# Ordering of the shared variance scratch tile in the GpSimd layer-norm step of the expert phase, with a clean-up of setup semaphores

A Trainium2 kernel in raw Bass, reviewed for correctness before it was run.

## The reference

~~~python
import numpy as np
import jax
import jax.numpy as jnp
def _softmax(x, axis=-1):
    return jax.nn.softmax(x, axis=axis)
def _gelu(x):
    return jax.nn.gelu(x, approximate=True)
def _silu(x):
    return jax.nn.silu(x)
def _sigmoid(x):
    return jax.nn.sigmoid(x)
def _layernorm(x, axis=-1, eps=1e-05):
    m = jnp.mean(x, axis=axis, keepdims=True)
    v = jnp.var(x, axis=axis, keepdims=True)
    return (x - m) / jnp.sqrt(v + eps)
def _scatter_add(tgt, idx, src, axis=0):
    return tgt.at[idx].add(src)
def _segment_sum(src, seg, n):
    return jax.ops.segment_sum(src, seg, n)
kernel_name = 'mk_macaron_d1_jaxref_r4_68d7b1'
def setup_inputs(seed: int=0):
    np.random.seed(seed)
    _w = jnp.asarray
    def _L0_attn_setup():
        import jax, jax.numpy as jnp
        import numpy as np
        import math
        D_MODEL, D_C, D_R, NH = (256, 128, 32, 16)
        HD = D_MODEL // NH
        B, T = (2, 512)
        def _rope_tables(T, d_R):
            inv_freq = 1.0 / 10000.0 ** (jnp.arange(0, d_R, 2, dtype=jnp.float32) / d_R)
            t = jnp.arange(T, dtype=jnp.float32)
            freqs = jnp.outer(t, inv_freq)
            return (jnp.cos(freqs), jnp.sin(freqs))
        def _rotary_apply(x, cos, sin):
            d = x.shape[-1]
            x1, x2 = (x[..., :d // 2], x[..., d // 2:])
            return jnp.concatenate([x1 * cos - x2 * sin, x2 * cos + x1 * sin], axis=-1)
        key = jax.random.key(seed)
        ks = jax.random.split(key, 8)
        s = lambda fan_in: 1.0 / math.sqrt(fan_in)
        return {'x': jax.random.normal(ks[0], (B, T, D_MODEL), jnp.float32), 'W_kv_down': jax.random.normal(ks[1], (D_MODEL, D_C), jnp.float32) * s(D_MODEL), 'W_k_up': jax.random.normal(ks[2], (D_C, D_MODEL), jnp.float32) * s(D_C), 'W_v_up': jax.random.normal(ks[3], (D_C, D_MODEL), jnp.float32) * s(D_C), 'W_q': jax.random.normal(ks[4], (D_MODEL, D_MODEL), jnp.float32) * s(D_MODEL), 'W_q_rope': jax.random.normal(ks[5], (D_MODEL, D_R), jnp.float32) * s(D_MODEL), 'W_k_rope': jax.random.normal(ks[6], (D_C, D_R), jnp.float32) * s(D_C), 'W_o': jax.random.normal(ks[7], (D_MODEL, D_MODEL), jnp.float32) * s(D_MODEL)}
    _L0_attn_in = _L0_attn_setup()
    def _L0_ffn_setup():
        import jax, jax.numpy as jnp
        import numpy as np
        B, S, D, E = (4, 1024, 256, 8)
        key = jax.random.key(seed)
        k1, k2, k3, k4, k5 = jax.random.split(key, 5)
        scale = 1.0 / np.sqrt(D)
        return {'x': jax.random.normal(k1, (B, S, D), dtype=jnp.float32), 'Wg': jax.random.normal(k2, (D, D), dtype=jnp.float32) * scale, 'bg': jnp.zeros((D,), dtype=jnp.float32), 'We': jax.random.normal(k3, (E, D, D), dtype=jnp.float32) * scale, 'be': jnp.zeros((E, D), dtype=jnp.float32)}
    _L0_ffn_in = _L0_ffn_setup()
    _d = {'L0_attn_x': _L0_attn_in['x'], 'L0_attn_W_kv_down': _L0_attn_in['W_kv_down'], 'L0_attn_W_k_up': _L0_attn_in['W_k_up'], 'L0_attn_W_v_up': _L0_attn_in['W_v_up'], 'L0_attn_W_q': _L0_attn_in['W_q'], 'L0_attn_W_q_rope': _L0_attn_in['W_q_rope'], 'L0_attn_W_k_rope': _L0_attn_in['W_k_rope'], 'L0_attn_W_o': _L0_attn_in['W_o'], 'L0_ffn_Wg': _L0_ffn_in['Wg'], 'L0_ffn_bg': _L0_ffn_in['bg'], 'L0_ffn_We': _L0_ffn_in['We'], 'L0_ffn_be': _L0_ffn_in['be']}
    _x0 = _d['L0_attn_x']
    _d['L0_attn_x'] = jax.random.normal(jax.random.fold_in(jax.random.key(seed), 1), (16, 512, 256), dtype=_x0.dtype)
    del _x0
    return _d
def reference(L0_attn_x, L0_attn_W_kv_down, L0_attn_W_k_up, L0_attn_W_v_up, L0_attn_W_q, L0_attn_W_q_rope, L0_attn_W_k_rope, L0_attn_W_o, L0_ffn_Wg, L0_ffn_bg, L0_ffn_We, L0_ffn_be):
    def _L0_attn_ref(x, W_kv_down, W_k_up, W_v_up, W_q, W_q_rope, W_k_rope, W_o):
        import jax, jax.numpy as jnp
        import numpy as np
        import math
        D_MODEL, D_C, D_R, NH = (256, 128, 32, 16)
        HD = D_MODEL // NH
        B, T = (2, 512)
        def _rope_tables(T, d_R):
            inv_freq = 1.0 / 10000.0 ** (jnp.arange(0, d_R, 2, dtype=jnp.float32) / d_R)
            t = jnp.arange(T, dtype=jnp.float32)
            freqs = jnp.outer(t, inv_freq)
            return (jnp.cos(freqs), jnp.sin(freqs))
        def _rotary_apply(x, cos, sin):
            d = x.shape[-1]
            x1, x2 = (x[..., :d // 2], x[..., d // 2:])
            return jnp.concatenate([x1 * cos - x2 * sin, x2 * cos + x1 * sin], axis=-1)
        Bb, Tt, _ = x.shape
        cos, sin = _rope_tables(Tt, D_R)
        cos = cos[None]
        sin = sin[None]
        c_kv = x @ W_kv_down
        k_rope = _rotary_apply(c_kv @ W_k_rope, cos, sin)
        k = (c_kv @ W_k_up).reshape(Bb, Tt, NH, HD)
        v = (c_kv @ W_v_up).reshape(Bb, Tt, NH, HD)
        q = (x @ W_q).reshape(Bb, Tt, NH, HD)
        q_rope = _rotary_apply(x @ W_q_rope, cos, sin)
        scale = math.sqrt(HD + D_R)
        scores = jnp.einsum('bqhd,bkhd->bhqk', q, k)
        scores = scores + jnp.einsum('bqr,bkr->bqk', q_rope, k_rope)[:, None]
        scores = scores / scale
        causal = jnp.triu(jnp.ones((Tt, Tt), dtype=bool), k=1)
        scores = jnp.where(causal[None, None], -jnp.inf, scores)
        w = jax.nn.softmax(scores, axis=-1)
        attn = jnp.einsum('bhqk,bkhd->bqhd', w, v).reshape(Bb, Tt, D_MODEL)
        return attn @ W_o
    def _L0_ffn_ref(x, Wg, bg, We, be):
        import jax, jax.numpy as jnp
        import numpy as np
        B, S, D, E = (4, 1024, 256, 8)
        probs = jax.nn.softmax(x @ Wg + bg, axis=-1)
        idx = jnp.argmax(probs, axis=-1)
        p = jnp.take_along_axis(probs, idx[..., None], axis=-1)[..., 0]
        e_idx = idx % We.shape[0]
        h = jax.nn.relu(jnp.einsum('bsd,edf->besf', x, We) + be[None, :, None, :])
        onehot = jax.nn.one_hot(e_idx, We.shape[0], dtype=x.dtype)
        out = jnp.einsum('besf,bse->bsf', h, onehot) * p[..., None]
        return out
    x = L0_attn_x
    x = x + 0.5 * _L0_ffn_ref(_layernorm(x, axis=-1), L0_ffn_Wg, L0_ffn_bg, L0_ffn_We, L0_ffn_be)
    x = x + _L0_attn_ref(_layernorm(x, axis=-1), L0_attn_W_kv_down, L0_attn_W_k_up, L0_attn_W_v_up, L0_attn_W_q, L0_attn_W_q_rope, L0_attn_W_k_rope, L0_attn_W_o)
    x = x + 0.5 * _L0_ffn_ref(_layernorm(x, axis=-1), L0_ffn_Wg, L0_ffn_bg, L0_ffn_We, L0_ffn_be)
    return x
_drawn_inputs = setup_inputs
def setup_inputs(seed=0):
    import zlib
    import numpy as np
    out = dict(_drawn_inputs(seed))
    spreads = {'L0_ffn_bg': (0.0, 0.8), 'L0_ffn_be': (0.0, 0.8)}
    factors = {}
    for name, (base, spread) in spreads.items():
        noise = np.random.default_rng([zlib.crc32(name.encode()), seed]).standard_normal(out[name].shape)
        drawn = base * np.exp(spread * noise) if base else spread * noise
        out[name] = jnp.asarray(drawn.astype(out[name].dtype))
    for name, factor in factors.items():
        out[name] = (out[name] * factor).astype(out[name].dtype)
    return out
~~~

## The kernel before

This version failed with a data race:

~~~text
RaceCondition: Single-core race (core 0)
WRITE(f1_veps) without proper synchronization with prior op READ(f1_veps) which is Pool instruction #16, but this WRITE is only synchronized with Pool instructions through #15.
Prior Instruction I-600 :  PL TensorTensor wait:S[f1_ln_eps]>=1 out=[dt.float32@f1_mv_set+1:[[32, 128], [2, 4]]] in=[dt.float32@f1_veps_set:[[4, 128], [1, 4]], dt.float32@f1_power_set:[[4, 128], [1, 4]]] op=AluOpType.pow  update:S[f1_ln_rstd]++1
Current Instruction I-603 :  PL TensorScalarPtr out=[dt.float32@f1_veps_set:[[4, 128], [1, 4]]] in=[dt.float32@f1_mv_set+9:[[32, 128], [2, 4]], 0.00001] op0=AluOpType.add reverse0=False op1=AluOpType.bypass reverse1=False apply_transpose=False is_tensor_scalar_addr=False is_scalar_tensor_tensor=False is_tensor_tensor_scan=False negate_second_output=False  update:S[f1_ln_eps]++1
~~~

Parts that the change does not touch are left out, as marked.

~~~python
from contextlib import ExitStack
import concourse.bass as bass
from concourse import mybir
from concourse.alu_op_type import AluOpType as ALU
F32 = mybir.dt.float32
F16 = mybir.dt.float16
BF16 = mybir.dt.bfloat16
I32 = mybir.dt.int32
U32 = mybir.dt.uint32
ACT = mybir.ActivationFunctionType
AX_X = mybir.AxisListType.X
P = 128
D = 256
DC = D // P
C = 128
R = 32
NH = 16
HD = D // NH
T = 512
TT = T // P
E = 8
EPS = 1e-5
GT = 4
GR = 4
RING = 8
ROW = D + 4
MASKED = -1e30
GH = 4
NG = NH // GH
HR = 2 * HD
KC = HR + 2 * R
ROW_MAX = KC
SCALE = float(HD + R) ** -0.5
def ffn_phase(nc, name, psum, const, x_in, x_out, routed, Wg, bg, We, be):
    tokens = x_in.shape[0]
    groups = tokens // (GT * P)
    xv = x_in.rearrange("(g t p) d -> g p t d", p=P, t=GT)
    region = (routed.shape[0] - P) // E
    spare = E * region
    HALF = RING // 2
    sorted_tiles = -(-(tokens // P + E - 1) // RING) * RING
    ctx = ExitStack()
    with ctx:
        def sb(n, shape, dt=F32):
            return ctx.enter_context(nc.sbuf_tensor(f"{name}_{n}", shape, dt))
        def sem(n, count=0):
            if count:
                return [ctx.enter_context(nc.semaphore(f"{name}_{n}{k}")) for k in range(count)]
            return ctx.enter_context(nc.semaphore(f"{name}_{n}"))
        wg = sb("wg", [P, DC, D])
        we = sb("we", [P, DC, E * D])
        beb = sb("beb", [P, E * D])
        bg_row = sb("bg_row", [1, D])
        bg_rest = sb("bg_rest", [1, 2, D])
        bg3 = sb("bg3", [1, 3, D], BF16)
        bg_rows = sb("bg_rows", [3, D], BF16)
        ones = sb("ones", [P, P], BF16)
        before = sb("before", [P, P], BF16)
        power = sb("power", [P, GT])
        ids = sb("ids", [P, E])
        zeros = sb("zeros", [P, ROW])
        x = sb("x", [P, GR, GT, D])
        rows = sb("rows", [P, GR, GT, ROW])
        stats = sb("stats", [P, 2, GT, 6])
        mv = sb("mv", [P, GR, GT, 2])
        veps = sb("veps", [P, GT])
        xn = sb("xn", [P, 2, GT, D])
        xT = sb("xT", [P, 2, DC, GT * P])
        top = sb("top", [P, 2, GT, 8])
        top_at = sb("top_at", [P, 2, GT, 8], U32)
        ntop = sb("ntop", [P, 2, GT])
        expert_i = sb("expert_i", [P, GT], U32)
        expert = sb("expert", [P, GT])
        onehot = sb("onehot", [P, 2, GT, E], BF16)
        junk = sb("junk", [P, GT, D])
        esum = sb("esum", [P, 2, GT])
        prob = sb("prob", [P, GT])
        token = sb("token", [P, GT])
        base = sb("base", [P, 2, E])
        rank = sb("rank", [P, GT, E])
        chosen = sb("chosen", [P, GT, E])
        row_f = sb("row_f", [P, GT])
        row_i = sb("row_i", [P, GR, GT], U32)
        N = sorted_tiles
        start_f = sb("start_f", [P, E])
        start_i = sb("start_i", [P, E], I32)
        count = sb("count", [P, E])
        tiles_i = sb("tiles_i", [P, E], I32)
        tiles_f = sb("tiles_f", [P, E])
        ends = sb("ends", [P, E])
        one8 = sb("one8", [P, E])
        tile_no = sb("tile_no", [P, N])
        past = sb("past", [P, N, E])
        past_tiles = sb("past_tiles", [P, N, E])
        owner = sb("owner", [P, N])
        first_tile = sb("first_tile", [P, N])
        local = sb("local", [P, N])
        is_owner = sb("is_owner", [P, N, E])
        owned = sb("owned", [P, N, E])
        owner_count = sb("owner_count", [P, N])
        at_f = sb("at_f", [P, N])
        at_i = sb("at_i", [P, N], I32)
        column_f = sb("column_f", [P, N])
        column_i = sb("column_i", [P, N], I32)
        lane = sb("lane", [P, 1])
        lane_no = sb("lane_no", [P, N])
        skip = sb("skip", [P, N])
        srow = sb("srow", [P, RING, ROW])
        sxn = sb("sxn", [P, HALF, D])
        sxT = sb("sxT", [P, HALF, DC, P])
        pre = sb("pre", [P, HALF, D])
        act_out = sb("act_out", [P, HALF, D])
        y = sb("y", [P, RING, D])
        to_i = sb("to_i", [P, RING], U32)
        xT_ps = psum[0:2]
        gate_ps = psum[2:6]
        rank_ps = psum[6:8]
        sxT_ps = psum[0:HALF]
        product_ps = psum[HALF:2 * HALF]
        w_loaded = sem("w_loaded")
        bg_loaded = sem("bg_loaded")
        we_loaded = sem("we_loaded")
        made = sem("made")
        power_set = sem("power_set")
        masks_made = sem("masks_made")
        bg_step = sem("bg_step")
        bg_ready = sem("bg_ready")
        bg_placed = sem("bg_placed")
        x_loaded = sem("x_loaded", GR)
        ln_stats = sem("ln_stats")
        ln_aggr = sem("ln_aggr")
        ln_eps = sem("ln_eps")
        ln_rstd = sem("ln_rstd")
        xn_ready = sem("xn_ready")
        xT_ps_ready = sem("xT_ps_ready")
        xT_ready = sem("xT_ready")
        gate_ready = sem("gate_ready")
        top_step = sem("top_step")
        top_ready = sem("top_ready")
        gate_read = sem("gate_read")
        exp_done = sem("exp_done")
        mark_step = sem("mark_step")
        route_step = sem("route_step")
        onehot_ready = sem("onehot_ready")
        rank_ready = sem("rank_ready")
        rows_ready = sem("rows_ready")
        scattered = sem("scattered", GR)
        x_copied = sem("x_copied")
        padded = sem("padded")
        plan_step = sem("plan_step")
        plan_ready = sem("plan_ready")
        srow_loaded = sem("srow_loaded", RING)
        sxn_ready = sem("sxn_ready")
        sxT_ps_ready = sem("sxT_ps_ready")
        sxT_ready = sem("sxT_ready")
        product_ready = sem("product_ready")
        pre_ready = sem("pre_ready")
        act_ready = sem("act_ready")
        y_ready = sem("y_ready")
        y_stored = sem("y_stored", RING)
        ROUTE_STEPS = 8
        MARK_STEPS = 2
        def at(i, k):
            return i + k // GR, k % GR
        def tile_at(i, k):
            return i + k // RING, k % RING
        def gate_steps(eng, step):
            turns = groups // GR
            for k in range(GR):
                step(0, k, True, False)
            with eng.Fori(1, turns - 1) as i:
                for k in range(GR):
                    step(i, k, False, False)
            for k in range(GR):
                step(turns - 1, k, False, True)
        def tile_steps(eng, step):
            turns = N // RING
            for k in range(RING):
                step(0, k, True, False)
            with eng.Fori(1, turns - 1) as i:
                for k in range(RING):
                    step(i, k, False, False)
            for k in range(RING):
                step(turns - 1, k, False, True)
        with nc.Block() as block:
            @block.sync
            def _(sp):
                sp.dma_start(bg_row[:], bg.rearrange("(o f) -> o f", o=1)).then_inc(bg_loaded, 16)
                for k in range(2):
                    sp.dma_start(x[:, k], xv[k]).then_inc(x_loaded[k], 16)
                sp.dma_start(wg[:], Wg.rearrange("(c p) f -> p c f", p=P)).then_inc(w_loaded, 16)
                sp.wait_ge(bg_ready, 1)
                for part in range(3):
                    sp.dma_start(bg_rows[part:part + 1, :], bg3[:, part, :]).then_inc(bg_placed, 16)
                for k in range(2, GR):
                    sp.dma_start(x[:, k], xv[k]).then_inc(x_loaded[k], 16)
                for c in range(DC):
                    sp.dma_start(we[:, c, :].rearrange("p (e f) -> p e f", e=E),
                                 We[:, c * P:(c + 1) * P, :].rearrange("e p f -> p e f")).then_inc(we_loaded, 16)
                sp.dma_start(beb[:], be.rearrange("e f -> (e f)").partition_broadcast(P)).then_inc(we_loaded, 16)
                sp.wait_ge(made, 2)
                sp.dma_start(routed[spare:spare + P, :], zeros[:]).then_inc(padded, 16)
                with sp.Fori(1, groups // GR) as i:
                    for k in range(GR):
                        sp.wait_ge(xn_ready, GR * (i - 1) + k + 1)
                        sp.nop(nofuse=True)
                        sp.wait_ge(x_copied, GR * (i - 1) + k + 1)
                        sp.nop(nofuse=True)
                        sp.dma_start(x[:, k], xv[GR * i + k]).then_inc(x_loaded[k], 16)
                sp.wait_ge(plan_ready, 1)
                for e in range(E):
                    row = sp.value_load(start_i[0:1, e:e + 1], min_val=0, max_val=spare - P)
                    sp.dma_start(routed[bass.ds(row, P), :], zeros[:]).then_inc(padded, 16)
                sp.wait_ge(padded, 16 * (E + 1))
                for k in range(GR):
                    sp.wait_ge(scattered[k], 16 * GT * (groups // GR))
                def load(j, k):
                    row = sp.value_load(at_i[0:1, bass.ds(j, 1)], min_val=0, max_val=spare)
                    sp.dma_start(srow[:, k, :], routed[bass.ds(row, P), :]).then_inc(srow_loaded[k], 16)
                sp.wait_ge(plan_ready, 2)
                for k in range(RING):
                    load(k, k)
                with sp.Fori(1, N // RING) as i:
                    for k in range(RING):
                        sp.wait_ge(y_ready, RING * (i - 1) + k + 1)
                        sp.nop(nofuse=True)
                        load(RING * i + k, k)
            @block.gpsimd
            def _(pool):
                nc.gpsimd.memset(power[:], -0.5).then_inc(power_set, 1)
                nc.gpsimd.memset(ones[:], 1.0)
                nc.gpsimd.memset(before[:], 1.0).then_inc(made, 1)
                pool.wait_ge(made, 1)
                nc.gpsimd.affine_select(out=before[:], in_=before[:], compare_op=ALU.is_gt, fill=0.0,
                                        base=0, pattern=[[1, P]], channel_multiplier=-1).then_inc(masks_made, 1)
                pool.wait_ge(power_set, 1)
                def deviation(i, k):
                    n = GR * i + k
                    pool.wait_ge(ln_aggr, n + 1)
                    pool.nop(nofuse=True)
                    nc.gpsimd.tensor_scalar(veps[:], mv[:, k, :, 1], EPS, None, ALU.add).then_inc(ln_eps, 1)
                    pool.wait_ge(ln_eps, n + 1)
                    nc.gpsimd.tensor_tensor(mv[:, k, :, 1], veps[:], power[:], ALU.pow).then_inc(ln_rstd, 1)
                def scatter(i, k):
                    n = GR * i + k
                    pool.wait_ge(x_copied, n + 1)
                    pool.nop(nofuse=True)
                    pool.wait_ge(rows_ready, n + 1)
                    pool.nop(nofuse=True)
                    for t in range(GT):
                        nc.gpsimd.indirect_dma_start(
                            out=routed, out_offset=bass.IndirectOffsetOnAxis(ap=row_i[:, k, t:t + 1], axis=0),
                            in_=rows[:, k, t, :], in_offset=None).then_inc(scattered[k], 16)
                def step(i, k, first, last):
                    if not (last and k >= GR - 2):
                        deviation(*at(i, k + 2))
                    if not (first and k == 0):
                        scatter(*at(i - 1, k + GR - 1))
                for k in range(2):
                    deviation(0, k)
                nc.gpsimd.memset(zeros[:], 0.0)
                nc.gpsimd.memset(one8[:], 1.0)
                nc.gpsimd.iota(ids[:], [[1, E]], base=0, channel_multiplier=0, allow_small_or_imprecise_dtypes=True)
                nc.gpsimd.iota(tile_no[:], [[1, N]], base=0, channel_multiplier=0, allow_small_or_imprecise_dtypes=True)
                nc.gpsimd.iota(lane[:], [[0, 1]], base=0, channel_multiplier=1, allow_small_or_imprecise_dtypes=True)
                nc.gpsimd.iota(token[:], [[P, GT]], base=0, channel_multiplier=1, allow_small_or_imprecise_dtypes=True)
                nc.gpsimd.iota(base[:, 0, :], [[region, E]], base=0, channel_multiplier=0,
                               allow_small_or_imprecise_dtypes=True)
                nc.gpsimd.iota(start_f[:], [[region, E]], base=0, channel_multiplier=0,
                               allow_small_or_imprecise_dtypes=True).then_inc(made, 1)
                gate_steps(pool, step)
                scatter(groups // GR - 1, GR - 1)
                def combine(i, k, first, last):
                    j = RING * i + k
                    pool.wait_ge(y_ready, j + 1)
                    pool.nop(nofuse=True)
                    nc.gpsimd.indirect_dma_start(
                        out=x_out, out_offset=bass.IndirectOffsetOnAxis(ap=to_i[:, k:k + 1], axis=0),
                        in_=y[:, k, :], in_offset=None, bounds_check=tokens - 1,
                        oob_is_err=False).then_inc(y_stored[k], 16)
                tile_steps(pool, combine)
                for k in range(RING):
                    pool.wait_ge(y_stored[k], 16 * (N // RING))
            @block.scalar
            def _(act):
                act.preload_act_table(ACT.Exp)
                def transposed(i, k, first):
                    n = GR * i + k
                    for c in range(DC):
                        act.wait_ge(xT_ps_ready, DC * n + c + 1)
                        if c == 0 and not (first and k < 2):
                            act.wait_ge(gate_ready, 2 * (n - 1))
                        nc.scalar.activation(xT[:, k % 2, c, :], xT_ps[c][:], ACT.Copy).then_inc(xT_ready, 1)
                def copy_x(i, k, first):
                    n = GR * i + k
                    act.wait_ge(x_loaded[k], 16 * (i + 1))
                    if not first:
                        act.wait_ge(scattered[k], 16 * GT * i)
                    nc.scalar.activation(rows[:, k, :, 0:D], x[:, k], ACT.Copy).then_inc(x_copied, 1)
                def exps(i, k, first):
                    n = GR * i + k
                    for h in range(2):
                        act.wait_ge(top_ready, 2 * n + h + 1)
                        for t in range(2 * h, 2 * h + 2):
                            if not (first and k == 0):
                                act.wait_ge(exp_done, GT * (n - 1) + t + 1)
                            if not (first and k < 2) and t == 0:
                                act.wait_ge(route_step, ROUTE_STEPS * (n - 2) + 1)
                            nc.scalar.activation(junk[:, t, :], gate_ps[2 * (k % 2) + h][:, (t % 2) * D:(t % 2 + 1) * D], ACT.Exp,
                                                 bias=ntop[:, k % 2, t:t + 1],
                                                 accum_out=esum[:, k % 2, t:t + 1]).then_inc(exp_done, 1)
                def step(i, k, first, last):
                    if not (last and k == GR - 1):
                        to = at(i, k + 1)
                        transposed(*to, first and k < GR - 1)
                    copy_x(i, k, first)
                    exps(i, k, first)
                transposed(0, 0, True)
                gate_steps(act, step)
                def expert_out(i, k, first):
                    j = RING * i + k
                    act.wait_ge(pre_ready, j + 1)
                    if not (first and k < HALF):
                        act.wait_ge(y_ready, j - HALF + 1)
                    nc.scalar.activation(act_out[:, k % HALF, :], pre[:, k % HALF, :], ACT.Relu,
                                         scale=srow[:, k, D + 2:D + 3]).then_inc(act_ready, 1)
                def tile_transposed(i, k, first):
                    j = RING * i + k
                    act.wait_ge(sxT_ps_ready, j + 1)
                    if not (first and k < HALF):
                        act.wait_ge(product_ready, j - HALF + 1)
                    nc.scalar.activation(sxT[:, k % HALF], sxT_ps[k % HALF][:, 0:DC * P].rearrange("p (c t) -> p c t", c=DC),
                                         ACT.Copy).then_inc(sxT_ready, 1)
                def tile_step(i, k, first, last):
                    if not (last and k == RING - 1):
                        tile_transposed(*tile_at(i, k + 1), first and k < RING - 1)
                    expert_out(i, k, first)
                tile_transposed(0, 0, True)
                tile_steps(act, tile_step)
            @block.vector
            def _(dve):
                dve.wait_ge(bg_loaded, 16)
                nc.vector.tensor_copy(bg3[:, 0, :], bg_row[:]).then_inc(bg_step, 1)
                dve.wait_ge(bg_step, 1)
                nc.vector.tensor_tensor(bg_rest[:, 0, :], bg_row[:], bg3[:, 0, :], ALU.subtract).then_inc(bg_step, 1)
                dve.wait_ge(bg_step, 2)
                nc.vector.tensor_copy(bg3[:, 1, :], bg_rest[:, 0, :]).then_inc(bg_step, 1)
                dve.wait_ge(bg_step, 3)
                nc.vector.tensor_tensor(bg_rest[:, 1, :], bg_rest[:, 0, :], bg3[:, 1, :], ALU.subtract).then_inc(bg_step, 1)
                dve.wait_ge(bg_step, 4)
                nc.vector.tensor_copy(bg3[:, 2, :], bg_rest[:, 1, :]).then_inc(bg_ready, 1)
                def statistics(i, k, first):
                    n = GR * i + k
                    dve.wait_ge(x_loaded[k], 16 * (i + 1))
                    if not (first and k < 2):
                        dve.wait_ge(ln_aggr, n - 1)
                    for t in range(GT):
                        last = nc.vector.bn_stats(stats[:, k % 2, t, :], x[:, k, t, :])
                    last.then_inc(ln_stats, 1)
                    dve.wait_ge(ln_stats, n + 1)
                    if not first:
                        dve.wait_ge(rows_ready, n - GR + 1)
                    dve.nop(nofuse=True)
                    for t in range(GT):
                        last = nc.vector.bn_aggr(mv[:, k, t, :], stats[:, k % 2, t, :])
                    last.then_inc(ln_aggr, 1)
                def normalise(i, k, first):
                    n = GR * i + k
                    dve.wait_ge(ln_rstd, n + 1)
                    if not (first and k < 2):
                        dve.wait_ge(xT_ps_ready, DC * (n - 1))
                    for t in range(GT):
                        last = nc.vector.tensor_scalar(xn[:, k % 2, t, :], x[:, k, t, :], mv[:, k, t, 0:1],
                                                       mv[:, k, t, 1:2], ALU.subtract, ALU.mult)
                    last.then_inc(xn_ready, 1)
                def tops(i, k, first):
                    n = GR * i + k
                    for h in range(2):
                        logits = gate_ps[2 * (k % 2) + h]
                        pair = slice(2 * h, 2 * h + 2)
                        dve.wait_ge(gate_ready, 2 * n + h + 1)
                        if h == 0 and not (first and k < 2):
                            dve.wait_ge(exp_done, GT * (n - 1))
                            dve.wait_ge(onehot_ready, n - 1)
                        dve.nop(nofuse=True)
                        for t in range(2 * h, 2 * h + 2):
                            last = nc.vector.max(top[:, k % 2, t, :], logits[:, (t % 2) * D:(t % 2 + 1) * D])
                        last.then_inc(top_step, 1)
                        dve.wait_ge(top_step, 2 * n + h + 1)
                        dve.nop(nofuse=True)
                        nc.vector.tensor_scalar(ntop[:, k % 2, pair], top[:, k % 2, pair, 0], -1.0, None, ALU.mult)
                        for t in range(2 * h, 2 * h + 2):
                            last = nc.vector.max_index(top_at[:, k % 2, t, :], top[:, k % 2, t, :],
                                                       logits[:, (t % 2) * D:(t % 2 + 1) * D])
                        last.then_inc(top_ready, 1)
                def mark(i, k, first):
                    n = GR * i + k
                    step = MARK_STEPS * n
                    if not (first and k == 0):
                        dve.wait_ge(onehot_ready, n)
                    dve.wait_ge(top_ready, 2 * n + 2)
                    nc.vector.tensor_scalar(expert_i[:], top_at[:, k % 2, :, 0], E - 1, None, ALU.bitwise_and).then_inc(mark_step, 1)
                    dve.wait_ge(mark_step, step + 1)
                    nc.vector.tensor_copy(expert[:], expert_i[:]).then_inc(mark_step, 1)
                    dve.wait_ge(mark_step, step + 2)
                    if not (first and k < 2):
                        dve.wait_ge(rows_ready, n - 1)
                    nc.vector.tensor_tensor(onehot[:, k % 2], ids[:].unsqueeze(1).broadcast_to([P, GT, E]),
                                            expert[:].unsqueeze(2).broadcast_to([P, GT, E]), ALU.is_equal).then_inc(onehot_ready, 1)
                def route(i, k, first):
                    n = GR * i + k
                    step = ROUTE_STEPS * n
                    if not (first and k == 0):
                        dve.wait_ge(rows_ready, n)
                    dve.wait_ge(exp_done, GT * (n + 1))
                    nc.vector.reciprocal(prob[:], esum[:, k % 2, :]).then_inc(route_step, 1)
                    dve.wait_ge(rank_ready, n + 1)
                    counted = rank_ps[k % 2]
                    nc.vector.tensor_tensor(rank[:], counted[:, 0:GT * E].rearrange("p (t e) -> p t e", t=GT),
                                            base[:, k % 2, :].unsqueeze(1).broadcast_to([P, GT, E]),
                                            ALU.add).then_inc(route_step, 1)
                    nc.vector.tensor_tensor(base[:, 1 - k % 2, :], counted[:, GT * E:GT * E + E], base[:, k % 2, :],
                                            ALU.add).then_inc(route_step, 1)
                    dve.wait_ge(route_step, step + 2)
                    nc.vector.tensor_tensor(chosen[:], rank[:], onehot[:, k % 2], ALU.mult).then_inc(route_step, 1)
                    nc.vector.tensor_scalar(rows[:, k, :, D + 2], prob[:], 0.5, None, ALU.mult).then_inc(route_step, 1)
                    nc.vector.tensor_copy(rows[:, k, :, D + 3], token[:]).then_inc(route_step, 1)
                    dve.wait_ge(route_step, step + 4)
                    nc.vector.tensor_reduce(row_f[:], chosen[:], AX_X, ALU.add).then_inc(route_step, 1)
                    nc.vector.tensor_copy(rows[:, k, :, D:D + 2], mv[:, k])
                    dve.wait_ge(route_step, step + 6)
                    nc.vector.tensor_scalar(token[:], token[:], float(GT * P), None, ALU.add).then_inc(route_step, 1)
                    dve.wait_ge(route_step, step + 7)
                    nc.vector.tensor_copy(row_i[:, k, :], row_f[:]).then_inc(rows_ready, 1)
                def step(i, k, first, last):
                    if not (last and k >= GR - 2):
                        statistics(*at(i, k + 2), first and k < GR - 2)
                    if not (last and k == GR - 1):
                        normalise(*at(i, k + 1), first and k < GR - 1)
                    tops(i, k, first)
                    if not first:
                        dve.wait_ge(scattered[k], 16 * GT * i)
                    mark(i, k, first)
                    if not (first and k == 0):
                        route(*at(i - 1, k + GR - 1), first)
                for k in range(2):
                    statistics(0, k, True)
                normalise(0, 0, True)
                dve.wait_ge(made, 2)
                gate_steps(dve, step)
                route(groups // GR - 1, GR - 1, False)
                dve.wait_ge(rows_ready, groups)
                nc.vector.tensor_tensor(count[:], base[:, 0, :], start_f[:], ALU.subtract).then_inc(plan_step, 1)
                nc.vector.tensor_copy(start_i[:], base[:, 0, :]).then_inc(plan_ready, 1)
                dve.wait_ge(plan_step, 1)
                nc.vector.tensor_scalar(tiles_f[:], count[:], float(P - 1), None, ALU.add).then_inc(plan_step, 1)
                dve.wait_ge(plan_step, 2)
                nc.vector.tensor_copy(tiles_i[:], tiles_f[:]).then_inc(plan_step, 1)
                dve.wait_ge(plan_step, 3)
                nc.vector.tensor_scalar(tiles_i[:], tiles_i[:], 7, None, ALU.arith_shift_right).then_inc(plan_step, 1)
# ... lines 461 to 604 left out
def attention_phase(nc, psum, const, x_in, x_out, W, rope_table, scratch):
    NB = x_in.shape[0] // T
# ... lines 607 to 609 left out
    with ctx:
        def sb(n, shape, dt=F32):
            return ctx.enter_context(nc.sbuf_tensor(f"at_{n}", shape, dt))
        def sem(n):
            return ctx.enter_context(nc.semaphore(f"at_{n}"))
# ... lines 615 to 627 left out
        veps = sb("veps", [P, TT])
        power = sb("power", [P, TT])
        rstd = sb("rstd", [P, TT])
        xn = sb("xn", [P, TT, D])
# ... lines 632 to 647 left out
        K_OFF = [0, T, T + 3 * P + P, T + 3 * P]
        K_N = [T - P * j for j in range(TT)]
# ... lines 650 to 655 left out
        SC = psum[0:3]
        MX = psum[3:5]
        O = psum[5]
        PJ = psum[6:8]
# ... lines 660 to 667 left out
        var_eps = sem("var_eps")
        ln_rstd = sem("ln_rstd")
        xn_ready = sem("xn_ready")
        pj_ready = [sem("pj_ready0"), sem("pj_ready1")]
# ... lines 672 to 688 left out
        U_XT, U_CKV, U_QR, U_KR, U_Q, U_K, U_V = (0, 1), 2, 3, 5, (4, 6), (7, 8), (9, 10)
        N_SC = 3 * NH
        N_MX = 12 * NG
        N_O = NG + 2
        N_PJ = (6, 5)
        N_ROT = 6
        N_WRITE = 5
        N_STACK = 6
        STEP_UNITS = {1: (0, 1), 2: (2,), 3: (3, 4), 4: (5, 6), 5: (7, 8)}
# ... lines 698 to 702 left out
        with nc.Block() as block:
# ... lines 704 to 797 left out
            def _(pool):
                nc.gpsimd.memset(power[:], -0.5).then_inc(var_eps, 1)
                nc.gpsimd.memset(maskq[:], 0.0)
                nc.gpsimd.memset(maskk[:], 0.0).then_inc(zeroed, 1)
# ... lines 802 to 806 left out
                def ln(b):
# ... lines 808 to 810 left out
                    pool.wait_ge(var_eps, b + 2)
                    nc.gpsimd.tensor_tensor(rstd[:], veps[:], power[:], ALU.pow).then_inc(ln_rstd, 1)
                def part_rotary(b, first):
                    if not first:
# ... lines 815 to 838 left out
            def _(dve):
# ... lines 840 to 849 left out
                def ln_apply(b, first):
                    dve.wait_ge(ln_rstd, b + 1)
                    if not first:
                        dve.wait_ge(pj_ready[1], pj(b - 1, U_XT[1])[1] + 1)
# ... lines 854 to 1172 left out
def build(nc, a, rope_table, out):
    N = a["x"].shape[0]
    x1 = nc.dram_tensor("x1", [N, D], F32, kind="Internal").ap()
    x2 = nc.dram_tensor("x2", [N, D], F32, kind="Internal").ap()
    routed = nc.dram_tensor("routed", [E * (N + P) + P, ROW], F32, kind="Internal").ap()
    scratch = {k: nc.dram_tensor(f"scratch_{k}", [N // T, D, 2, T], F16, kind="Internal").ap()
               for k in ("q", "k_hi", "k_lo")}
    scratch["nmax"] = nc.dram_tensor("scratch_nmax", [N // T, NG, GH * T], F16, kind="Internal").ap()
    with ExitStack() as ctx:
        psum = [ctx.enter_context(nc.psum_tensor(f"bank{i}", [P, 512], F32)) for i in range(8)]
        ident = ctx.enter_context(nc.sbuf_tensor("ident", [P, P], F32))
        identb = ctx.enter_context(nc.sbuf_tensor("identb", [P, P], BF16))
        made = ctx.enter_context(nc.semaphore("ident_made"))
# ... lines 1186 to 1199 left out
def rope_constants(np):
    inv = (np.float32(1.0) / np.power(np.float32(10000.0), np.arange(0, R, 2, dtype=np.float32) / np.float32(R))).astype(np.float32)
    angle = np.outer(inv, np.arange(T, dtype=np.float32)).astype(np.float32)
    cos, sin = np.cos(angle), np.sin(angle)
    return np.concatenate([cos, cos, -sin, sin])
def kernel(**inputs):
# ... lines 1206 to 1217 left out
    aps = {n: nc.dram_tensor(f"in_{n}", v.shape, mybir.dt.from_np(v.dtype), kind="ExternalInput").ap()
           for n, v in arrays.items()}
    out = nc.dram_tensor("out", arrays["x"].shape, F32, kind="ExternalOutput").ap()
# ... lines 1221 to 1224 left out
~~~

## The change

The expert phase computes the reciprocal standard deviation on GpSimd in two instructions that pass through one scratch tile, `veps`. The change makes each `deviation` after the first wait on `ln_rstd` for the previous power instruction before it refills that tile. It also drops the unused `gate_read` and the separate `power_set`, relying on the existing `made` wait to cover the `power` constant.

~~~diff
--- before.py
+++ after.py
@@ -120,9 +120,8 @@
         w_loaded = sem("w_loaded")
         bg_loaded = sem("bg_loaded")
         we_loaded = sem("we_loaded")
         made = sem("made")
-        power_set = sem("power_set")
         masks_made = sem("masks_made")
         bg_step = sem("bg_step")
         bg_ready = sem("bg_ready")
         bg_placed = sem("bg_placed")
@@ -136,9 +135,8 @@
         xT_ready = sem("xT_ready")
         gate_ready = sem("gate_ready")
         top_step = sem("top_step")
         top_ready = sem("top_ready")
-        gate_read = sem("gate_read")
         exp_done = sem("exp_done")
         mark_step = sem("mark_step")
         route_step = sem("route_step")
         onehot_ready = sem("onehot_ready")
@@ -226,17 +224,18 @@
                         sp.nop(nofuse=True)
                         load(RING * i + k, k)
             @block.gpsimd
             def _(pool):
-                nc.gpsimd.memset(power[:], -0.5).then_inc(power_set, 1)
+                nc.gpsimd.memset(power[:], -0.5)
                 nc.gpsimd.memset(ones[:], 1.0)
                 nc.gpsimd.memset(before[:], 1.0).then_inc(made, 1)
                 pool.wait_ge(made, 1)
                 nc.gpsimd.affine_select(out=before[:], in_=before[:], compare_op=ALU.is_gt, fill=0.0,
                                         base=0, pattern=[[1, P]], channel_multiplier=-1).then_inc(masks_made, 1)
-                pool.wait_ge(power_set, 1)
-                def deviation(i, k):
+                def deviation(i, k, first=False):
                     n = GR * i + k
+                    if not first:
+                        pool.wait_ge(ln_rstd, n)
                     pool.wait_ge(ln_aggr, n + 1)
                     pool.nop(nofuse=True)
                     nc.gpsimd.tensor_scalar(veps[:], mv[:, k, :, 1], EPS, None, ALU.add).then_inc(ln_eps, 1)
                     pool.wait_ge(ln_eps, n + 1)
@@ -256,9 +255,9 @@
                         deviation(*at(i, k + 2))
                     if not (first and k == 0):
                         scatter(*at(i - 1, k + GR - 1))
                 for k in range(2):
-                    deviation(0, k)
+                    deviation(0, k, k == 0)
                 nc.gpsimd.memset(zeros[:], 0.0)
                 nc.gpsimd.memset(one8[:], 1.0)
                 nc.gpsimd.iota(ids[:], [[1, E]], base=0, channel_multiplier=0, allow_small_or_imprecise_dtypes=True)
                 nc.gpsimd.iota(tile_no[:], [[1, N]], base=0, channel_multiplier=0, allow_small_or_imprecise_dtypes=True)
~~~

## The check

The check is the build for the chip, then a run in the instruction-level simulator with its race detector on. The run must end, and the outputs must be finite and agree with the reference within bounds. The ways it can end:

A. it passes
B. a data race: two accesses to the same memory (SBUF, PSUM or DRAM) that nothing orders, a PSUM bank conflict among them
C. a semaphore race: a wait that different increments can meet, or an increment or clear that is not ordered with a wait and can change what the wait sees
D. deadlock or hang: instructions wait on each other for ever, whether the build finds the cycle, the simulator stops, or the run times out
E. NaN or inf turns up in an output or on the way
F. wrong values: finite, but they differ from the reference by more than the check allows
G. a read of memory that was never written or still holds another tile's data, or an access out of bounds
H. the build refuses the kernel: no space, an operand or instruction that the hardware rules do not allow, or a check of the builder such as low-precision accumulation
I. the chip stops the program with an error

## The review, before the run

**The reported race on `veps`.** `veps` has one copy, written by the Pool `tensor_scalar` and read by the Pool `pow`. Only `pow` increments `ln_rstd`, once per tile. Deviation n now runs `pool.wait_ge(ln_rstd, n)` first, so pows 0 to n-1 have completed before `veps` is rewritten. Deviation 0 passes `first=True` and has no earlier reader. Deviation 1 waits for 1, and the first loop call, `at(0, 2)`, waits for 2. The write after the read is closed on every trip.

**Counts.** There are 8192 tokens, so `groups` = 16 and `turns` = 4. Deviations are 2 in the prologue (n = 0, 1), 4 in turn 0 (2 to 5), 8 in the Fori (6 to 13) and 2 in the last turn (14, 15). That makes 16 increments, and the largest new wait is 15. `at(i, k + 2)` carries into i+1 for k = 2, 3, so n stays consecutive.

**Deadlock.** The new wait is on Pool's own earlier instruction, so it adds no cycle. DVE step n needs `ln_rstd` at n+2 for `normalise(n+1)`. Pool issues that deviation in step n-1, behind only `scatter(n-3)`. That scatter needs the route done in DVE step n-2. Safe.

**Removal of `power_set`.** `memset(power)` now increments nothing. It precedes `memset(before).then_inc(made, 1)` on Pool, and `pool.wait_ge(made, 1)` comes before any deviation. The old race message reports Pool order as "through #15", so waiting on a later Pool compute instruction covers the earlier compute ones. The Trainium skill's "GPSIMD Engine Reference" says completion needs all eight cores, which supports this on the chip. The second `made` increment comes after that wait, so it cannot satisfy it.

**Names.** No shown line still uses `power_set` or `gate_read`.

**`mv`.** The Pool `tensor_scalar` reads column 1 after `ln_aggr`. `pow` writes the same column after `wait_ge(ln_eps, n + 1)`. DVE reads it in `normalise` after `wait_ge(ln_rstd, n + 1)`. The next `bn_aggr` into the slot comes after that `normalise` and after `wait_ge(rows_ready, n - GR + 1)`, which covers the copy into `rows`. Safe.

**`rows` and `row_i`.** ACT waits `scattered[k]` at 16·GT·i. DVE takes the same wait one step before `route` writes that slot. Pool waits `x_copied` and `rows_ready` before the scatter. Safe.

**Route counters.** `route` makes eight `route_step` increments, matching `ROUTE_STEPS = 8`. Its waits at +2, +4, +6 and +7 name the right producers.

**Gate PSUM banks.** ACT reads a gate bank only after `top_ready`, which `max_index` raises, so DVE and ACT do not overlap there.

**Consecutive waits.** Two waits before one `nop(nofuse=True)` already occur on DVE in `statistics`, so the form is not new to the builder.

**Numerics.** `pow(var + eps, -0.5)` in fp32 is unchanged by this edit, and variance plus 1e-5 is positive. The argmax over 256 gates is sensitive to small errors, but the edit does not alter them.

**Least trusted place.** Attention's `ln(b)` has the same pattern: single `veps` and `rstd` tiles and a Pool `pow`. It waits `var_eps` at b+2, which counts the `power` memset plus b+1 later increments. The shown lines contain no wait on `ln_rstd` before `veps` is refilled. Safety depends on the next batch's statistics following `ln_apply(b)`, which waits `ln_rstd` at b+1, or on Pool's rotary work waiting for that batch's projections. Either would order it, and the batch pipeline makes that likely, but the lines are hidden. The earlier run stopped at the second deviation of `f1`, so nothing later has been exercised in this form.

Chances: A 0.70, B 0.14, C 0.03, D 0.03, E 0.01, F 0.05, G 0.02, H 0.015, I 0.005.

Forecast: A

## The result

The version passed the check.

## Why

The fault to remove was on `veps`, one tile per phase with no second copy. The earlier run printed both accesses: `PL TensorTensor` reads `f1_veps` and writes `f1_mv_set+1`, then `PL TensorScalarPtr` writes `f1_veps` and reads `f1_mv_set+9`. A slot of `mv` holds GT·2 = 8 floats, so offset 1 is column 1 of slot 0 and offset 9 is column 1 of slot 1. These are the power of deviation 0 and the add of deviation 1. The write was synchronised "through #15" only and the read was #16, because `pool.wait_ge(ln_eps, n + 1)` covers the add and not the power after it.

The new line `pool.wait_ge(ln_rstd, n)` supplies the missing order. In the printed lines of this phase only the power instruction increments `ln_rstd`, once per deviation, so the value n means powers 0 to n-1 are complete. With 8192 tokens, `groups` is 16 and `turns` is 4. The calls run n = 0 and 1 before the loop, 2 to 5 in turn 0, 6 to 13 in the Fori and 14 and 15 in the last turn. The sequence has no gap, so every wait names the power directly before it.

Two slips there would have mattered. Waiting for `n - 1` would leave the latest power unordered, which is the earlier race again. Waiting for `n + 1` would hang: the wait comes first in Pool's program, and the power that raises `ln_rstd` to n+1 comes later in that same program and could not issue. Passing `first=True` for both prologue calls would also restore the printed race.

The second risk was dropping `power_set`. `memset(power[:], -0.5)` now has no increment. Pool issues it before `nc.gpsimd.memset(before[:], 1.0).then_inc(made, 1)`, and `pool.wait_ge(made, 1)` stands before every deviation. The detector's wording, "through #15", shows that it counts Pool instructions in order, so a wait on a later compute instruction covers the earlier compute ones. The other increment of `made` sits on the `start_f` iota, after the prologue deviations, so it cannot meet this wait. The wait on `ln_eps` before the first power names a still later Pool instruction, the add, so by the same count it covers `memset(power)` as well.

The new wait adds no cross-engine cycle, since its producer is earlier on the same engine. The first two deviations need `ln_aggr` 1 and 2, which DVE raises in its prologue, before its own `dve.wait_ge(made, 2)`. Pool can therefore reach the second `made` increment.

`power_set` and `gate_read` have no remaining use in the printed lines, and the passing build agrees for the rest.

The attention phase has the same shape: Pool reads `veps[:]` into `rstd[:]` through `pow`. The pass shows that this is ordered, since the change does not touch it and the detector accepted it. Which line orders it is not settled by what is printed. A run with only one of the two edits, the new wait or the removal of `power_set`, is not run.

## On a chip

The pass does not show how closely GpSimd's `pow` on the chip matches the simulator, and the argmax over 256 gates depends on the values normalised with it; nothing shown settles this. For the ordering, the Trainium skill's "GPSIMD Engine Reference" says that a Pool instruction completes only when all eight cores are done and that consecutive Pool instructions are not a barrier between cores, which supports relying on semaphore waits as this code does.

## The review in hindsight

The review was right, and two steps decided it. It counted the deviations as 2, 4, 8 and 2 and found that `pool.wait_ge(ln_rstd, n)` always names the power directly before the refill. It then read "through #15" as a count along Pool's order, which lets the wait on `made` cover `memset(power)` without its own semaphore.

It also checked that the added wait closes no cycle, by following `normalise`, `deviation` and `scatter` across steps. That chain holds when counted again.

Its doubt fell on the attention phase's `veps`, where the lines that would order the refill are left out. Keeping 0.14 on a data race was fair: the earlier run had stopped in `f1`, so it was no evidence for that phase. The review named two possible orderings and did not claim either. The pass shows that some ordering exists but not which.

## What to carry to other kernels

When one scratch tile passes between two instructions of the same engine, look for two waits (or explicit drains): one before the read, and one before the next write that covers the last reader, whether it names that reader or something ordered behind it. Here the first existed and the second did not, and the race detector rejected that even though both instructions sit on Pool. When a setup semaphore is removed, find a remaining wait on a later compute instruction of the same engine (not on a DMA it issues) that stands before the first use, and check that no other increment of that semaphore can meet it early.
